# A change to a kernel

A Trainium2 kernel in Tile for eight cores. Each change is traced through the code before it is run; then its result is given, and at the end why.

## The inputs

From the reference program:

~~~python
kernel_name = 'mk_flamingo_gated_d1_seqx_r4_5b9086'
~~~

The reference program's inputs, by name, type and shape, before any split over the cores:

~~~text
x: bfloat16 [4, 512, 256]
ctx_1024: bfloat16 [4, 512, 256]
g_xattn: bfloat16 [1]
g_ffn: bfloat16 [1]
L0_xattn_Wq: bfloat16 [256, 256]
L0_xattn_bq: bfloat16 [256]
L0_xattn_Wk: bfloat16 [256, 256]
L0_xattn_bk: bfloat16 [256]
L0_xattn_Wv: bfloat16 [256, 256]
L0_xattn_bv: bfloat16 [256]
L0_xattn_Wo: bfloat16 [256, 256]
L0_xattn_bo: bfloat16 [256]
L0_ffn_q_node_w: bfloat16 [15, 256]
L0_ffn_q_node_b: bfloat16 [15]
L0_ffn_q_w1: bfloat16 [16, 256, 64]
L0_ffn_q_b1: bfloat16 [16, 64]
L0_ffn_q_w2: bfloat16 [16, 64, 256]
L0_ffn_q_b2: bfloat16 [16, 256]
L0_ffn_k_node_w: bfloat16 [15, 256]
L0_ffn_k_node_b: bfloat16 [15]
L0_ffn_k_w1: bfloat16 [16, 256, 64]
L0_ffn_k_b1: bfloat16 [16, 64]
L0_ffn_k_w2: bfloat16 [16, 64, 256]
L0_ffn_k_b2: bfloat16 [16, 256]
L0_ffn_v_node_w: bfloat16 [15, 256]
L0_ffn_v_node_b: bfloat16 [15]
L0_ffn_v_w1: bfloat16 [16, 256, 64]
L0_ffn_v_b1: bfloat16 [16, 64]
L0_ffn_v_w2: bfloat16 [16, 64, 256]
L0_ffn_v_b2: bfloat16 [16, 256]
~~~

## The kernel

This version passes the check below.

~~~python
from contextlib import ExitStack
import ml_dtypes
import numpy as np
import concourse.bass as bass
from concourse import mybir
from concourse.kernels.custom_comms.operand import DstId, get_peer_info, remote_transfer
from concourse.libnrt import PhysicalAddress, logical_to_physical_core_id
F32 = mybir.dt.float32
F16 = mybir.dt.float16
BF = mybir.dt.bfloat16
ACT = mybir.ActivationFunctionType
ALU = mybir.AluOpType
AX = mybir.AxisListType
BIG = 2.0**100
SHIFT = -16 * float(np.log(2.0))
NODE_POS = {"k": 0, "v": 32, "q": 64}
def input_shard_spec():
    b = ("core_a", "core_b")
    return {"x": (b, None, None), "ctx_1024": (b, None, None)}
def _tree_matrix():
    rows = np.zeros((16, 16), np.float32)
    for leaf in range(16):
        node = leaf + 15
        rights = 0
        while node > 0:
            parent = (node - 1) // 2
            right = node == 2 * parent + 2
            rows[parent, leaf] = 1.0 if right else -1.0
            rights += int(right)
            node = parent
        rows[15, leaf] = -rights
    return rows
def kernel(tc, ins, outs):
    nc = tc.nc
    out = outs[0]
    PE, V, S, G, SP = nc.tensor, nc.vector, nc.scalar, nc.gpsimd, nc.sync
    tree = _tree_matrix()
    bf = ml_dtypes.bfloat16
    def u16(m):
        return np.ascontiguousarray(m).view(np.uint16).reshape(128, -1)
    rm = np.zeros((128, 2), np.float32)
    for h in range(8):
        rm[16 * h : 16 * h + 16, h % 2] = 1.0
    c1 = np.concatenate([u16(np.eye(128).astype(bf)), u16(np.eye(128, dtype=np.float16)), u16(rm)], axis=1)
    c_1 = nc.inline_tensor(c1.view(bf), name="c_1")
    pl = np.zeros((128, 96), np.float16)
    nb = np.zeros((128, 2), bf)
    pm = np.zeros((96, 1024), bf)
    for n in NODE_POS.values():
        pl[n : n + 16, n : n + 16] = tree
        pl[n + 15, n + 16] = 1.0
        nb[n + 15] = 1.0
        pm[n : n + 16] = np.repeat(np.eye(16), 64, axis=1) * -BIG
    c2 = np.zeros((2, 128, 418), np.uint16)
    for p in range(2):
        mt = (np.arange(128)[:, None] <= 2 * np.arange(64)[None, :] + p).astype(bf)
        c2[p] = np.concatenate([u16(mt), u16(pl), u16(nb), u16(np.eye(128, dtype=np.float32))], axis=1)
    c_2 = nc.inline_tensor(c2.view(bf), name="c_2")
    c_pm = nc.inline_tensor(pm, name="c_pm")
    mk = np.zeros((2, 128, 256), np.float32)
    for p in range(2):
        mk[p] = np.where(np.arange(256)[None, :] <= 2 * np.arange(128)[:, None] + p, 0.0, -1e30)
    c_mask = nc.inline_tensor(mk, name="c_mask")
    par = nc.sync.snap(nc.sync.partition_id() % 2)
    para = nc.scalar.snap(nc.scalar.partition_id() % 2)
    with (
        tc.sbuf_pool(name="w", bufs=1) as W,
        tc.sbuf_pool(name="wk", bufs=2) as WK,
        tc.psum_pool(name="ps", bufs=3) as PS,
        tc.psum_pool(name="po", bufs=1) as PO,
    ):
        idle = W.tile([128, 512], BF, name="idle")
        V.memset(idle[:], 0.0)
        kvpeer = W.tile([128, 2, 2, 256], F16, name="kvpeer")
        every = W.tile([128, 2, 8, 256], BF, name="every")
        def sb(shape, dt, name, src=None):
            t = W.tile(shape, dt, name=name)
            if src is not None:
                SP.dma_start(out=t[:], in_=src)
            return t
        wraw = {}
        def loadw(n):
            wraw[n] = sb([128, 2, 256], BF, n + "_raw", ins["L0_xattn_" + n].rearrange("(t p) d -> p t d", p=128))
        cs1 = sb([128, 260], BF, "cs1", c_1[:, :])
        idbf = cs1[:, 0:128]
        id16 = cs1[:, 128:256].bitcast(F16)
        rowm = cs1[:, 256:260].bitcast(F32)
        x_sb = sb([128, 2, 256], BF, "x_sb")
        xv = ins["x"].rearrange("b (t q two) d -> two b q t d", t=2, two=2)
        S.dma_start(out=x_sb[:], in_=xv[bass.ds(para, 1), 0])
        bcb = W.tile([128, 4], BF, name="bcb")
        S.dma_start(out=bcb[:, 0:2], in_=ins["L0_xattn_bq"].rearrange("(t p) -> p t", p=128))
        S.dma_start(out=bcb[:, 2:4], in_=ins["L0_xattn_bk"].rearrange("(t p) -> p t", p=128))
        loadw("Wq")
        loadw("Wk")
        ctx_sb = sb([128, 4, 256], BF, "ctx_sb", ins["ctx_1024"][0].rearrange("(t p) d -> p t d", p=128))
        loadw("Wv")
        warm = W.tile([128, 2], F32, name="warm")
        V.memset(warm[:], 0.0)
        S.activation(warm[:, 0:1], warm[:, 1:2], ACT.Exp)
        bvb = sb([128, 256], BF, "bvb", ins["L0_xattn_bv"][:].unsqueeze(0).to_broadcast([128, 256]))
        gg = W.tile([128, 2], BF, name="gg")
        SP.dma_start(out=gg[:, 0:1], in_=ins["g_xattn"][:].unsqueeze(0).to_broadcast([128, 1]))
        SP.dma_start(out=gg[:, 1:2], in_=ins["g_ffn"][:].unsqueeze(0).to_broadcast([128, 1]))
        bob = sb([128, 256], BF, "bob", ins["L0_xattn_bo"][:].unsqueeze(0).to_broadcast([128, 256]))
        cs2 = sb([128, 418], BF, "cs2")
        SP.dma_start(out=cs2[:], in_=c_2[bass.ds(par, 1)][0])
        maskT = cs2[:, 0:64]
        pleaf = cs2[0:96, 64:160].bitcast(F16)
        nbc = cs2[0:96, 160:161]
        id32 = cs2[:, 162:418].bitcast(F32)
        V.memset(every[:], 0.0)
        loadw("Wo")
        nw_raw = W.tile([96, 256], BF, name="nw_raw")
        V.memset(nw_raw[:], 0.0)
        for n, o in NODE_POS.items():
            SP.dma_start(out=nbc[o : o + 15, :], in_=ins[f"L0_ffn_{n}_node_b"][:].unsqueeze(1))
            SP.dma_start(out=nw_raw[o : o + 15, :], in_=ins[f"L0_ffn_{n}_node_w"][:, :])
        pm_s = sb([96, 1024], BF, "pm_s", c_pm[:, :])
        b2_s = W.tile([96, 3, 256], BF, name="b2_s")
        V.memset(b2_s[:], 0.0)
        w1, w2, w1raw = {}, {}, {}
        for i, (n, o) in enumerate(NODE_POS.items()):
            w1r = sb([128, 16, 128], BF, "w1r" + n, ins[f"L0_ffn_{n}_w1"].rearrange("l (p e) h -> p l (e h)", e=2))
            w1[n] = W.tile([128, 2, 16, 64], BF, name="w1" + n)
            w1raw[n] = w1r
            SP.dma_start(out=pm_s[o + 16 : o + 17, :], in_=ins[f"L0_ffn_{n}_b1"].rearrange("l h -> (l h)").unsqueeze(0))
            SP.dma_start(out=b2_s[o : o + 16, i, :], in_=ins[f"L0_ffn_{n}_b2"][:, :])
            w2[n] = sb([128, 8, 256], BF, "w2" + n, ins[f"L0_ffn_{n}_w2"].rearrange("(m l) h o -> (l h) m o", l=2))
        phalf = W.tile([128, 2], F32, name="phalf")
        G.memset(phalf[:], -0.5)
        shift = W.tile([128, 1], F32, name="shift")
        G.memset(shift[:], SHIFT)
        PT = [W.tile([128, 2 * t + 2, 16, 128], BF, name=f"PT{t}") for t in range(2)]
        for t in range(2):
            G.memset(PT[t][:, 2 * t + 1, :, 0:64], 0.0)
        V16 = W.tile([128, 4, 16, 17], F16, name="V16")
        G.memset(V16[:, :, :, 16:17], 1.0)
        nsel = W.tile([96, 2, 3, 128], F16, name="nsel")
        G.memset(nsel[:], 0.0)
        def ps(dt=F32, n=512):
            return PS.tile([128, n], dt, tag="m", name="m")
        def fill(n, w=256):
            p = ps()
            for _ in range(n):
                PE.matmul(p[:, 0:w], lhsT=idle[:, 0:128], rhs=idle[:, 0:w], start=True, stop=True)
        wT = {}
        def transw(n, copy):
            p = ps(BF, 1024)
            for dc in range(2):
                for oc in range(2):
                    PE.transpose(p[:, dc * 256 + oc * 128 : dc * 256 + (oc + 1) * 128], wraw[n][:, oc, dc * 128 : (dc + 1) * 128], idbf[:])
            wT[n] = W.tile([128, 2, 256], BF, name=n + "_T")
            copy(wT[n][:], p[:, 0:512].rearrange("p (a b) -> p a b", a=2))
        def layernorm(src, dst, t):
            st = WK.tile([128, 6], F32, name="st")
            ag = WK.tile([128, 2], F32, name="ag")
            rs = WK.tile([128, 1], F32, name="rs")
            V.bn_stats(st[:], src[:, t, :])
            V.bn_aggr(ag[:], st[:])
            V.tensor_scalar(rs[:], ag[:, 1:2], 1e-5, None, op0=ALU.add)
            G.tensor_tensor(rs[:], rs[:], phalf[:, 0:1], op=ALU.pow)
            V.tensor_scalar(dst[:, t, :], src[:, t, :], ag[:, 0:1], rs[:, 0:1], op0=ALU.subtract, op1=ALU.mult)
        xn = W.tile([128, 2, 256], F16, name="xn")
        xst = W.tile([128, 2, 6], F32, name="xst")
        xag = W.tile([128, 2, 2], F32, name="xag")
        xrs = W.tile([128, 2], F32, name="xrs")
        bcol = W.tile([128, 4], F32, name="bcol")
        bqm = W.tile([128, 2, 2], F32, name="bqm")
        xnT = W.tile([128, 2, 256], F16, name="xnT")
        Q32 = W.tile([128, 2, 2, 256], F16, name="Q32")
        ctxT = W.tile([128, 2, 512], BF, name="ctxT")
        KT = W.tile([128, 2, 512], F16, name="KT")
        tg = W.tile([128, 2], F32, name="tg")
        xb = W.tile([128, 2, 256], F32, name="xb")
        tgbo = W.tile([128, 256], F32, name="tgbo")
        nbn = W.tile([96, 1], F32, name="nbn")
        def arrange(n, half):
            ls = slice(8 * half, 8 * half + 8)
            G.tensor_copy(w1[n][:, :, ls], w1raw[n][:, ls].rearrange("p l (e h) -> p e l h", e=2))
        def x_norm():
            for t in range(2):
                V.bn_stats(xst[:, t], x_sb[:, t, :])
                V.bn_aggr(xag[:, t], xst[:, t])
            V.tensor_scalar(xrs[:], xag[:, :, 1], 1e-5, None, op0=ALU.add)
            G.tensor_tensor(xrs[:], xrs[:], phalf[:], op=ALU.pow)
        def x_apply(t):
            V.tensor_scalar(xn[:, t, :], x_sb[:, t, :], xag[:, t, 0:1], xrs[:, t : t + 1], op0=ALU.subtract, op1=ALU.mult)
        def ctx_transpose():
            for dc in range(2):
                p = ps(BF, 1024)
                for t in range(4):
                    PE.transpose(p[:, t * 128 : (t + 1) * 128], ctx_sb[:, t, dc * 128 : (dc + 1) * 128], idbf[:])
                (V.tensor_copy if dc else S.copy)(ctxT[:, dc], p[:, 0:512])
        def keys(half, gs):
            hs = slice(half * 256, half * 256 + 256)
            for g in gs:
                p = ps()
                for dc in range(2):
                    PE.matmul(p[:, 0:256], lhsT=wT["Wk"][:, dc, g * 128 : (g + 1) * 128], rhs=ctxT[:, dc, hs], start=dc == 0, stop=dc == 1)
                if half:
                    V.tensor_scalar(KT[:, g, hs], p[:, 0:256], bcol[:, 2 + g : 3 + g], None, op0=ALU.add)
                else:
                    S.activation(KT[:, g, hs], p[:, 0:256], ACT.Identity, bias=bcol[:, 2 + g : 3 + g])
        def qtrans(t):
            ts = slice(t * 128, (t + 1) * 128)
            p = ps(F16, 1024)
            for dc in range(2):
                PE.transpose(p[:, dc * 128 : (dc + 1) * 128], xn[:, t, dc * 128 : (dc + 1) * 128], id16[:])
            V.tensor_copy(xnT[:, :, ts], p[:, 0:256].rearrange("p (a b) -> p a b", a=2))
        def queries(t, g):
            ts = slice(t * 128, (t + 1) * 128)
            p = ps()
            for dc in range(2):
                PE.matmul(p[:, 0:128], lhsT=wT["Wq"][:, dc, g * 128 : (g + 1) * 128], rhs=xnT[:, dc, ts], start=dc == 0, stop=dc == 1)
            if t == 0:
                V.tensor_scalar(Q32[:, g, 0, ts], p[:, 0:128], bcol[:, g : g + 1], rowm[:, 0:1], op0=ALU.add, op1=ALU.mult)
                S.activation(Q32[:, g, 1, ts], p[:, 0:128], ACT.Identity, bias=bqm[:, 1, g : g + 1], scale=rowm[:, 1:2])
            else:
                q = WK.tile([128, 128], F16, name="q16")
                V.tensor_scalar(q[:], p[:, 0:128], bcol[:, g : g + 1], None, op0=ALU.add)
                for hh in range(2):
                    G.tensor_scalar(Q32[:, g, hh, ts], q[:], rowm[:, hh : hh + 1], None, op0=ALU.mult)
        def vals(kbs):
            for kb in kbs:
                p = ps()
                for dc in range(2):
                    PE.matmul(p[:, 0:256], lhsT=ctxT[:, dc, kb * 128 : (kb + 1) * 128], rhs=wT["Wv"][:, dc, :], start=dc == 0, stop=dc == 1)
                V.tensor_tensor(V16[:, kb, :, 0:16], p[:, 0:256].rearrange("p (h d) -> p h d", h=16), bvb[:].rearrange("p (h d) -> p h d", h=16), op=ALU.add)
        idx = {"k": 0, "v": 1, "q": 2}
        O16 = W.tile([128, 2, 256], F16, name="O16")
        x1 = W.tile([128, 2, 256], F32, name="x1")
        z = W.tile([128, 2, 256], F32, name="z")
        zh = W.tile([128, 2, 2, 128], F16, name="zh")
        zl = W.tile([128, 2, 2, 128], F16, name="zl")
        sel = W.tile([96, 2, 128], F16, name="sel")
        nwT = W.tile([128, 2, 96], BF, name="nwT")
        def node_weights():
            p = ps(BF, 1024)
            nwv = nw_raw.rearrange("n (p e) -> n e p", e=2)
            for e in range(2):
                PE.transpose(p[:, e * 96 : (e + 1) * 96], nwv[:, e, :], idbf[0:96, 0:96])
            V.tensor_copy(nwT[:], p[:, 0:192].rearrange("p (a b) -> p a b", a=2))
        def heads(j):
            r, g, hh = j // 4, j // 2 % 2, j % 2
            return 8 * g + 2 * r + hh
        def scores(t, ST, order, aa):
            for kb in order:
                q0 = 128 * t if kb < 2 * t + 1 else 128 * t + 64
                w = 128 * (t + 1) - q0
                for a in aa:
                    s = ST.tile([128, 1024], F32, tag="st", name="st")
                    for g in range(2):
                        for i in range(2):
                            r = 2 * a + i
                            rs = slice(32 * r, 32 * r + 32)
                            c0 = i * 512 + g * 2 * w
                            PE.matmul(s[:, c0 : c0 + 2 * w], lhsT=KT[rs, g, kb * 128 : (kb + 1) * 128], rhs=Q32[rs, g, :, q0 : q0 + w], start=True, stop=True)
                    dst = PT[t][:, kb, 8 * a : 8 * a + 8, 128 - w : 128]
                    src = s.rearrange("p (i x) -> p i x", i=2)[:, :, 0 : 4 * w].rearrange("p i (h q) -> p i h q", h=4)
                    S.activation(dst.rearrange("p (i h) q -> p i h q", i=2), src, ACT.Exp, bias=shift[:, 0:1], scale=0.25)
                    yield
                    if kb >= 2 * t:
                        dd = PT[t][:, kb, 8 * a : 8 * a + 8, (kb - 2 * t) * 64 : (kb - 2 * t) * 64 + 64]
                        V.tensor_tensor(dd, dd, maskT[:].unsqueeze(1).to_broadcast([128, 8, 64]), op=ALU.mult)
                    yield
        rcs = W.tile([128, 2, 16], F32, name="rcs")
        def normalize(t, o):
            V.reciprocal(rcs[:, t], o[:, :, 16])
            V.tensor_tensor(O16[:, t, :].rearrange("p (h d) -> p h d", h=16), o[:, :, 0:16], rcs[:, t].unsqueeze(2).to_broadcast([128, 16, 16]), op=ALU.mult)
        flag = W.tile([1, 1], mybir.dt.int32, name="flag")
        def guard():
            ge = WK.tile([128, 32], F32, name="ge")
            rv = rcs.rearrange("p t h -> p (t h)")
            V.tensor_scalar(ge[:], rv, 2.0**-110, None, op0=ALU.is_ge)
            V.scalar_tensor_tensor(ge[:], rv, 2.0**100, ge[:], op0=ALU.is_le, op1=ALU.mult)
            ok = WK.tile([128, 2], F32, name="ok")
            G.memset(ok[:, 1:2], 1.0)
            V.tensor_reduce(ok[:, 0:1], ge[:], axis=AX.X, op=ALU.min)
            yield
            p = ps()
            PE.matmul(p[0:1, 0:1], lhsT=ok[:, 0:1], rhs=ok[:, 1:2], start=True, stop=True)
            V.tensor_copy(flag[:], p[0:1, 0:1])
            yield
        def attend_with_max():
            mask = W.tile([128, 256], F32, name="mask")
            SP.dma_start(out=mask[:], in_=c_mask[bass.ds(par, 1)][0])
            quad = W.tile([128, 4], F32, name="quad")
            V.memset(quad[:], 0.0)
            for r in range(4):
                V.memset(quad[32 * r : 32 * r + 32, r : r + 1], 1.0)
            with tc.For_i(0, 16) as h:
                g, r, hh = h // 8, h % 8 // 2, h % 2
                qh = WK.tile([128, 256], F16, name="qh")
                qv = Q32.rearrange("p g h q -> p (g h) q")
                V.tensor_copy(qh[:], qv[:, bass.ds(g * 2 + hh, 1)].rearrange("p o q -> p (o q)"))
                m = WK.tile([128, 1], F32, name="mh")
                V.tensor_copy(m[:], quad[:, bass.ds(r, 1)])
                V.tensor_scalar(qh[:], qh[:], m[:, 0:1], None, op0=ALU.mult)
                kh = WK.tile([128, 512], F16, name="kh")
                V.tensor_copy(kh[:], KT[:, bass.ds(g, 1)].rearrange("p o k -> p (o k)"))
                vh = WK.tile([128, 4, 17], F16, name="vh")
                V.tensor_copy(vh[:], V16[:, :, bass.ds(h, 1)].rearrange("p k o d -> p k (o d)"))
                for t in range(2):
                    nk = 256 * (t + 1)
                    p = ps()
                    PE.matmul(p[:, 0:nk], lhsT=qh[:, t * 128 : (t + 1) * 128], rhs=kh[:, 0:nk], start=True, stop=True)
                    s = WK.tile([128, 512], F32, name="s")
                    if t:
                        V.tensor_copy(s[:, 0:256], p[:, 0:256])
                    V.tensor_tensor(s[:, nk - 256 : nk], p[:, nk - 256 : nk], mask[:], op=ALU.add)
                    mx = WK.tile([128, 1], F32, name="mx")
                    V.tensor_reduce(mx[:], s[:, 0:nk], axis=AX.X, op=ALU.max, negate=True)
                    nmx = WK.tile([128, 1], F32, name="nmx")
                    V.tensor_scalar(nmx[:], mx[:], 0.25, None, op0=ALU.mult)
                    P = WK.tile([128, 512], F16, name="P")
                    S.activation(P[:, 0:nk], s[:, 0:nk], ACT.Exp, bias=nmx[:, 0:1], scale=0.25)
                    pt = ps(F16, 1024)
                    for kb in range(nk // 128):
                        PE.transpose(pt[:, kb * 128 : (kb + 1) * 128], P[:, kb * 128 : (kb + 1) * 128], id16[:])
                    Pt = WK.tile([128, 512], F16, name="Pt")
                    S.copy(Pt[:, 0:nk], pt[:, 0:nk])
                    o = PO.tile([128, 16, 17], F32, tag="o", name="o")
                    for kb in range(nk // 128):
                        PE.matmul(o[:, 0, :], lhsT=Pt[:, kb * 128 : (kb + 1) * 128], rhs=vh[:, kb, :], start=kb == 0, stop=kb == nk // 128 - 1)
                    rc = WK.tile([128, 1], F32, name="rc")
                    V.reciprocal(rc[:], o[:, 0, 16:17])
                    V.tensor_scalar(O16[:, t, bass.ds(h * 16, 16)], o[:, 0, 0:16], rc[:, 0:1], None, op0=ALU.mult)
        def values(t, order):
            o = PO.tile([128, 16, 17], F32, tag="o", name="o")
            for n, kb in enumerate(order):
                for j in range(16):
                    PE.matmul(o[:, heads(j), :], lhsT=PT[t][:, kb, j, :], rhs=V16[:, kb, heads(j), :], start=n == 0 and j == 0, stop=n == len(order) - 1 and j == 15, skip_group_check=True)
                    if j % 8 == 7:
                        yield
            normalize(t, o)
            yield
        def project(t):
            yield 3
            OT = WK.tile([128, 2, 128], F16, name="OT")
            p = ps(F16, 1024)
            for dc in range(2):
                PE.transpose(p[:, dc * 128 : (dc + 1) * 128], O16[:, t, dc * 128 : (dc + 1) * 128], id16[:])
            V.tensor_copy(OT[:], p[:, 0:256].rearrange("p (a b) -> p a b", a=2))
            yield 2
            p = ps()
            for dc in range(2):
                PE.matmul(p[:, 0:256], lhsT=OT[:, dc, :], rhs=wT["Wo"][:, dc, :], start=dc == 0, stop=dc == 1)
            V.scalar_tensor_tensor(x1[:, t, :], p[:, 0:256], tg[:, 0:1], xb[:, t, :], op0=ALU.mult, op1=ALU.add)
            layernorm(x1, z, t)
            yield 9
            zv = z[:, t, :].rearrange("n (p e) -> n e p", e=2)
            p = ps()
            for e in range(2):
                PE.transpose(p[:, e * 128 : (e + 1) * 128], zv[:, e, :], id32[:])
            pz = p[:, 0:256].rearrange("p (a b) -> p a b", a=2)
            V.tensor_copy(zh[:, t], pz)
            V.tensor_tensor(zl[:, t], pz, zh[:, t], op=ALU.subtract)
            yield 3
            p = ps()
            for e in range(2):
                PE.matmul(p[0:96, 0:128], lhsT=nwT[:, e, :], rhs=zh[:, t, e, :], start=e == 0, stop=False)
            yield 2
            for e in range(2):
                PE.matmul(p[0:96, 0:128], lhsT=nwT[:, e, :], rhs=zl[:, t, e, :], start=False, stop=e == 1)
            bits = WK.tile([96, 128], F16, name="bits")
            V.tensor_scalar(bits[:], p[0:96, 0:128], nbn[:, 0:1], None, op0=ALU.is_ge)
            yield 2
            p = ps()
            PE.matmul(p[0:96, 0:128], lhsT=pleaf[:], rhs=bits[:], start=True, stop=True)
            for n, o in NODE_POS.items():
                V.tensor_scalar(nsel[o : o + 32, t, idx[n], :], p[o : o + 32, 0:128], 0.0, None, op0=ALU.not_equal)
            V.tensor_scalar(sel[:, t, :], p[0:96, 0:128], 0.0, None, op0=ALU.is_equal)
        KV2 = [W.tile([128, 2, 256], F16, name=f"KV2_{t}") for t in range(2)]
        Q2 = W.tile([128, 2, 2, 128], F16, name="Q2")
        evac = [0]
        def relu(dst, src):
            evac[0] += 1
            if evac[0] % 2:
                V.tensor_scalar(dst, src, 0.0, None, op0=ALU.max)
            else:
                S.activation(dst, src, ACT.Relu)
        hpool = []
        def hidden(n, t, hT):
            for half in range(2):
                p = hpool[0].tile([128, 512], F32, tag="h", name="h")
                for mm in range(4):
                    m = 4 * half + mm
                    sl = p[:, mm * 128 : (mm + 1) * 128]
                    for e in range(2):
                        PE.matmul(sl, lhsT=w1[n][:, e, 2 * m : 2 * m + 2, :].rearrange("p l h -> p (l h)"), rhs=zh[:, t, e, :], start=e == 0, stop=False)
                    PE.matmul(sl, lhsT=pm_s[:, m * 128 : (m + 1) * 128], rhs=nsel[:, t, idx[n], :], start=False, stop=True)
                    if mm == 3:
                        relu(hT[:, 4 * half : 4 * half + 4, :], p.rearrange("p (a b) -> p a b", a=4))
                    yield
        def leaves(n, t, hT):
            i = idx[n]
            p = ps()
            if n == "v":
                for m in range(8):
                    PE.matmul(p[:, 0:256], lhsT=hT[:, m, :], rhs=w2[n][:, m, :], start=m == 0, stop=False)
                    if m % 2:
                        yield
                PE.matmul(p[:, 0:256], lhsT=sel[:, t, :], rhs=b2_s[:, i, :], start=False, stop=True)
                V.tensor_copy(KV2[t][:, 1, :], p[:, 0:256])
            else:
                for oc in range(2):
                    sl = p[:, oc * 128 : (oc + 1) * 128]
                    for m in range(8):
                        PE.matmul(sl, lhsT=w2[n][:, m, oc * 128 : (oc + 1) * 128], rhs=hT[:, m, :], start=m == 0, stop=False)
                        if m % 4 == 3:
                            yield
                    PE.matmul(sl, lhsT=b2_s[:, i, oc * 128 : (oc + 1) * 128], rhs=sel[:, t, :], start=False, stop=True)
                if n == "k":
                    V.tensor_copy(KV2[t][:, 0, :], p[:, 0:256])
                else:
                    V.tensor_copy(Q2[:, t], p[:, 0:256].rearrange("p (a b) -> p a b", a=2))
        pend = [None]
        def second():
            if pend[0] is not None and next(pend[0], "end") == "end":
                pend[0] = None
        def pipeline(work, flush=True):
            for n, t, hT in work:
                g = hidden(n, t, hT)
                for c in range(8):
                    next(g)
                    if c == 7:
                        next(g, None)
                    yield
                    for _ in range(2 if c >= 4 else 0):
                        if pend[0] is not None:
                            second()
                            yield
                while pend[0] is not None:
                    second()
                    yield
                pend[0] = leaves(n, t, hT)
            while flush and pend[0] is not None:
                second()
                yield
        def new_hT():
            return WK.tile([128, 8, 128], F16, name="hT", bufs=6)
        def merge(main, side):
            for n in side:
                for _ in range(n):
                    next(main, None)
            for _ in main:
                pass
        fin = W.tile([128, 2, 256], BF, name="fin")
        hctx = ExitStack()
        with tc.collective(replica_groups=[list(range(8))], shared_outs=[kvpeer[:], every[:]], sems=4) as cc:
            def send(to, mask_n, sem, src, dst_of):
                for arm in tc.SwitchCoreId([mybir.EngineType.Pool], n=128):
                    rank = arm.logical % 8
                    base = arm.logical - rank
                    peer = PhysicalAddress.from_phys(logical_to_physical_core_id(base + to(rank), arm.node_id_4, trn_type="TRN2"))
                    info = get_peer_info(arm.pa, peer)
                    eng = [e for e in range(16) if info.peer_dma_mask >> e & 1][:mask_n]
                    cc.remote_dma_fused(
                        [remote_transfer(dst_ids=[DstId(rid=peer.rid, pnc=peer.pnc)], dma_engine_mask=sum(1 << e for e in eng), remote_sem=cc.sems[sem].sem, src=src, dst=dst_of(rank))]
                    )
            with tc.manual_schedule(engines={mybir.EngineType.PE, mybir.EngineType.Activation, mybir.EngineType.DVE, mybir.EngineType.Pool}):
                fill(11)
                transw("Wq", S.copy)
                x_norm()
                V.tensor_copy(bcol[:], bcb[:])
                for c in range(2):
                    V.tensor_scalar(bqm[:, c], bcol[:, 0:2], rowm[:, c : c + 1], None, op0=ALU.mult)
                fill(3)
                transw("Wk", S.copy)
                ctx_transpose()
                x_apply(0)
                fill(2)
                keys(0, (0,))
                qtrans(0)
                fill(2)
                queries(0, 0)
                queries(0, 1)
                keys(0, (1,))
                x_apply(1)
                S.activation(tg[:], gg[:], ACT.Tanh)
                G.tensor_scalar(nbn[:], nbc, -1.0, None, op0=ALU.mult)
                with tc.psum_pool(name="st", bufs=2) as ST:
                    order = [0, 2, 3, 1]
                    v0, v1 = values(0, [0, 1]), values(1, order)
                    pj = project(0)
                    def go(g, n=1):
                        for _ in range(n):
                            next(g, None)
                    def xbias(t):
                        if t == 0:
                            G.tensor_scalar(tgbo[:], bob[:], tg[:, 0:1], None, op0=ALU.mult)
                        G.tensor_tensor(xb[:, t, :], tgbo[:], x_sb[:, t, :], op=ALU.add)
                    s0a, s0b = scores(0, ST, [0, 1], (0,)), scores(0, ST, [0, 1], (1,))
                    s1 = [scores(1, ST, order, (a,)) for a in range(2)]
                    go(s0a)
                    go(s0b)
                    qtrans(1)
                    transw("Wv", V.tensor_copy)
                    fill(2)
                    queries(1, 0)
                    queries(1, 1)
                    go(s0a)
                    fill(2)
                    go(s0a)
                    vals((0, 1))
                    go(s0b)
                    keys(1, (0,))
                    go(s0b)
                    xbias(0)
                    fill(2)
                    keys(1, (1,))
                    go(v0, 2)
                    go(s1[0])
                    go(s0a)
                    go(s0b)
                    fill(2)
                    go(v0, 3)
                    go(s1[1])
                    transw("Wo", V.tensor_copy)
                    vals((2,))
                    go(pj, 2)
                    go(s1[0])
                    vals((3,))
                    fill(2)
                    go(s1[0])
                    arrange("k", 0)
                    go(pj)
                    go(s1[1])
                    go(s1[1])
                    node_weights()
                    fill(3)
                    go(s1[0])
                    go(s1[0])
                    xbias(1)
                    go(v1, 2)
                    go(pj)
                    arrange("k", 1)
                    go(s1[1])
                    go(s1[1])
                    go(pj)
                    go(v1, 2)
                    go(pj)
                    go(s1[0])
                    go(s1[0])
                    go(pj)
                    go(s1[1])
                    go(s1[1])
                    arrange("v", 0)
                    arrange("v", 1)
                    go(v1, 2)
                    go(v1, 3)
                H = hctx.enter_context(tc.psum_pool(name="h", bufs=4))
                hpool.append(H)
                p1, gd = project(1), guard()
                def before():
                    yield next(p1)
                    step = next(p1)
                    next(gd)
                    yield step
                    next(p1)
                    arrange("q", 0)
                    arrange("q", 1)
                    yield 4
                    next(gd)
                hk, hv = new_hT(), new_hT()
                merge(pipeline([("k", 0, hk), ("v", 0, hv)], flush=False), before())
            safe = nc.values_load(flag[0:1, 0:1], min_val=0, max_val=128)
            with tc.If(safe < 128):
                attend_with_max()
                for t in range(2):
                    again = project(t)
                    for _ in range(8 if t == 0 else 3):
                        next(again, None)
                for g in (hidden("k", 0, hk), leaves("k", 0, hk), hidden("v", 0, hv)):
                    for _ in g:
                        pass
            with tc.manual_schedule(engines={mybir.EngineType.PE, mybir.EngineType.Activation, mybir.EngineType.DVE, mybir.EngineType.Pool}):
                def after():
                    yield 1
                    for _ in range(3):
                        yield next(p1, 0)
                merge(pipeline([("q", 0, new_hT())], flush=False), after())
                for _ in p1:
                    pass
                for _ in pipeline([("k", 1, new_hT()), ("v", 1, new_hT())]):
                    pass
            hctx.close()
            send(lambda r: r ^ 1, 16, 0, KV2[0][:], lambda r: kvpeer[:, 0])
            send(lambda r: r ^ 1, 16, 1, KV2[1][:], lambda r: kvpeer[:, 1])
            cc.wait_inc(cc.sems[0], 16, acquire=[kvpeer[:, 0]])
            cc.wait_inc(cc.sems[1], 16, acquire=[kvpeer[:, 1]])
            kv = [KV2[0][:], KV2[1][:], kvpeer[:, 0], kvpeer[:, 1]]
            def softmax2(t):
                p = ps()
                for j in range(4):
                    for oc in range(2):
                        PE.matmul(p[:, j * 128 : (j + 1) * 128], lhsT=Q2[:, t, oc, :], rhs=kv[j][:, 0, oc * 128 : (oc + 1) * 128], start=oc == 0, stop=oc == 1)
                mx = WK.tile([128, 1], F32, name="mx2")
                V.tensor_reduce(mx[:], p[:], axis=AX.X, op=ALU.max, negate=True)
                nmx = WK.tile([128, 1], F32, name="nmx2")
                V.tensor_scalar(nmx[:], mx[:], 0.0625, None, op0=ALU.mult)
                P2 = WK.tile([128, 512], F16, name="P2")
                den = WK.tile([128, 1], F32, name="den2")
                S.activation(P2[:], p[:], ACT.Exp, bias=nmx[:, 0:1], scale=0.0625, accum_out=den[:, 0:1])
                yield
                pt = ps(F16, 1024)
                for j in range(4):
                    PE.transpose(pt[:, j * 128 : (j + 1) * 128], P2[:, j * 128 : (j + 1) * 128], id16[:])
                PT2 = WK.tile([128, 512], F16, name="PT2")
                for hh in range(2):
                    hs = slice(hh * 256, (hh + 1) * 256)
                    (V.tensor_copy if hh else S.copy)(PT2[:, hs], pt[:, hs])
                rs = WK.tile([128, 1], F32, name="rs2")
                V.reciprocal(rs[:], den[:])
                rt = WK.tile([128, 1], F32, name="rt2")
                V.tensor_tensor(rt[:], rs[:], tg[:, 1:2], op=ALU.mult)
                yield
                po = ps()
                for j in range(4):
                    PE.matmul(po[:, 0:256], lhsT=PT2[:, j * 128 : (j + 1) * 128], rhs=kv[j][:, 1, :], start=j == 0, stop=j == 3)
                V.scalar_tensor_tensor(fin[:, t, :], po[:, 0:256], rt[:, 0:1], x1[:, t, :], op0=ALU.mult, op1=ALU.add)
                yield
            with tc.manual_schedule(engines={mybir.EngineType.PE}), tc.psum_pool(name="h2", bufs=2) as H:
                hpool[0] = H
                s0, s1 = softmax2(0), softmax2(1)
                next(s0)
                for _ in pipeline([("q", 1, new_hT())]):
                    pass
                next(s1)
                next(s0)
                next(s0)
                next(s1)
                next(s1)
            ov = out.rearrange("b (t q two) d -> t q b (two d)", t=2, two=2)
            for t in range(2):
                send(lambda r: 0, 8, 2 + t, fin[:, t, :], lambda r: every[:, t, r, :])
            ov = out.rearrange("b (t q two) d -> t q b (two d)", t=2, two=2)
            for t in range(2):
                for arm in tc.SwitchCoreId([mybir.EngineType.Pool], n=128):
                    if arm.logical % 8 == 0:
                        cc.wait_inc(cc.sems[2 + t], 64, acquire=[every[:, t]])
                SP.dma_start(out=ov[t], in_=every[:, t].rearrange("q (b two) d -> q b (two d)", two=2))
~~~

## The check

Each version is built for the chip and then run in the instruction-level simulator with its race detector on. The run must end, and the outputs must be finite and agree with the reference within bounds. A version can fail by a data race, a semaphore race, a deadlock, NaN or inf, wrong values, a read of memory that it has not written, or a refusal by the build. The simulator fills memory that was never written with NaN and refuses most reads of bytes that still belong to an earlier tile. Tile gives a tile its slot at its first write; tiles of one tag take their slots in the order in which the code first writes them, while other ready work may be reordered; a deadlock over slots is found when the kernel is built. The race detector takes semaphore waits and drains, with what follows from them, as order. Queue order serves between TensorE's matmuls and transposes, except in the row-tile case below; on another engine it does not order a compute instruction's write after an earlier compute instruction's read, whatever the distance. It also counts as data races, when nothing orders them, two engines on one PSUM bank and 32-partition quadrant, reads included; two matmuls from different row tiles of one tiling mode into one bank and quadrant; and two Pool instructions in which different Q7 cores both read or both write the same 16 partitions, the cores being counted from each operand's start partition. A wait on an engine's compute instruction covers its earlier compute instructions. Most reads of SBUF or PSUM bytes last written under another tensor's name are refused, padding included.

## Change 1, to the kernel above

~~~diff
--- before.py
+++ after.py
@@ -61,8 +61,7 @@
     for p in range(2):
         mk[p] = np.where(np.arange(256)[None, :] <= 2 * np.arange(128)[:, None] + p, 0.0, -1e30)
     c_mask = nc.inline_tensor(mk, name="c_mask")
-    par = nc.sync.snap(nc.sync.partition_id() % 2)
-    para = nc.scalar.snap(nc.scalar.partition_id() % 2)
+    par = nc.scalar.snap(nc.scalar.partition_id() % 2)
     with (
         tc.sbuf_pool(name="w", bufs=1) as W,
         tc.sbuf_pool(name="wk", bufs=2) as WK,
@@ -87,10 +86,16 @@
         rowm = cs1[:, 256:260].bitcast(F32)
         x_sb = sb([128, 2, 256], BF, "x_sb")
         xv = ins["x"].rearrange("b (t q two) d -> two b q t d", t=2, two=2)
-        S.dma_start(out=x_sb[:], in_=xv[bass.ds(para, 1), 0])
+        S.dma_start(out=x_sb[:], in_=xv[bass.ds(par, 1), 0])
         bcb = W.tile([128, 4], BF, name="bcb")
         S.dma_start(out=bcb[:, 0:2], in_=ins["L0_xattn_bq"].rearrange("(t p) -> p t", p=128))
         S.dma_start(out=bcb[:, 2:4], in_=ins["L0_xattn_bk"].rearrange("(t p) -> p t", p=128))
+        cs2 = sb([128, 418], BF, "cs2")
+        S.dma_start(out=cs2[:], in_=c_2[bass.ds(par, 1)][0])
+        maskT = cs2[:, 0:64]
+        pleaf = cs2[0:96, 64:160].bitcast(F16)
+        nbc = cs2[0:96, 160:161]
+        id32 = cs2[:, 162:418].bitcast(F32)
         loadw("Wq")
         loadw("Wk")
         ctx_sb = sb([128, 4, 256], BF, "ctx_sb", ins["ctx_1024"][0].rearrange("(t p) d -> p t d", p=128))
@@ -98,35 +103,41 @@
         warm = W.tile([128, 2], F32, name="warm")
         V.memset(warm[:], 0.0)
         S.activation(warm[:, 0:1], warm[:, 1:2], ACT.Exp)
+        nw_raw = W.tile([96, 256], BF, name="nw_raw")
+        V.memset(nw_raw[:], 0.0)
+        b2_s = W.tile([96, 3, 256], BF, name="b2_s")
+        V.memset(b2_s[:], 0.0)
+        V.memset(every[:], 0.0)
+        w1, w2, w1raw = {}, {}, {}
+        def load1(n):
+            w1raw[n] = sb([128, 16, 128], BF, "w1r" + n, ins[f"L0_ffn_{n}_w1"].rearrange("l (p e) h -> p l (e h)", e=2))
+            w1[n] = W.tile([128, 2, 16, 64], BF, name="w1" + n)
+        def load2(n):
+            w2[n] = sb([128, 8, 256], BF, "w2" + n, ins[f"L0_ffn_{n}_w2"].rearrange("(m l) h o -> (l h) m o", l=2))
+        def loadb(i, n):
+            o = NODE_POS[n]
+            SP.dma_start(out=pm_s[o + 16 : o + 17, :], in_=ins[f"L0_ffn_{n}_b1"].rearrange("l h -> (l h)").unsqueeze(0))
+            SP.dma_start(out=b2_s[o : o + 16, i, :], in_=ins[f"L0_ffn_{n}_b2"][:, :])
+        load1("k")
         bvb = sb([128, 256], BF, "bvb", ins["L0_xattn_bv"][:].unsqueeze(0).to_broadcast([128, 256]))
         gg = W.tile([128, 2], BF, name="gg")
         SP.dma_start(out=gg[:, 0:1], in_=ins["g_xattn"][:].unsqueeze(0).to_broadcast([128, 1]))
-        SP.dma_start(out=gg[:, 1:2], in_=ins["g_ffn"][:].unsqueeze(0).to_broadcast([128, 1]))
         bob = sb([128, 256], BF, "bob", ins["L0_xattn_bo"][:].unsqueeze(0).to_broadcast([128, 256]))
-        cs2 = sb([128, 418], BF, "cs2")
-        SP.dma_start(out=cs2[:], in_=c_2[bass.ds(par, 1)][0])
-        maskT = cs2[:, 0:64]
-        pleaf = cs2[0:96, 64:160].bitcast(F16)
-        nbc = cs2[0:96, 160:161]
-        id32 = cs2[:, 162:418].bitcast(F32)
-        V.memset(every[:], 0.0)
         loadw("Wo")
-        nw_raw = W.tile([96, 256], BF, name="nw_raw")
-        V.memset(nw_raw[:], 0.0)
+        load2("k")
+        for n, o in NODE_POS.items():
+            SP.dma_start(out=nw_raw[o : o + 15, :], in_=ins[f"L0_ffn_{n}_node_w"][:, :])
         for n, o in NODE_POS.items():
             SP.dma_start(out=nbc[o : o + 15, :], in_=ins[f"L0_ffn_{n}_node_b"][:].unsqueeze(1))
-            SP.dma_start(out=nw_raw[o : o + 15, :], in_=ins[f"L0_ffn_{n}_node_w"][:, :])
+        load1("v")
         pm_s = sb([96, 1024], BF, "pm_s", c_pm[:, :])
-        b2_s = W.tile([96, 3, 256], BF, name="b2_s")
-        V.memset(b2_s[:], 0.0)
-        w1, w2, w1raw = {}, {}, {}
-        for i, (n, o) in enumerate(NODE_POS.items()):
-            w1r = sb([128, 16, 128], BF, "w1r" + n, ins[f"L0_ffn_{n}_w1"].rearrange("l (p e) h -> p l (e h)", e=2))
-            w1[n] = W.tile([128, 2, 16, 64], BF, name="w1" + n)
-            w1raw[n] = w1r
-            SP.dma_start(out=pm_s[o + 16 : o + 17, :], in_=ins[f"L0_ffn_{n}_b1"].rearrange("l h -> (l h)").unsqueeze(0))
-            SP.dma_start(out=b2_s[o : o + 16, i, :], in_=ins[f"L0_ffn_{n}_b2"][:, :])
-            w2[n] = sb([128, 8, 256], BF, "w2" + n, ins[f"L0_ffn_{n}_w2"].rearrange("(m l) h o -> (l h) m o", l=2))
+        loadb(0, "k")
+        load2("v")
+        loadb(1, "v")
+        load1("q")
+        load2("q")
+        loadb(2, "q")
+        SP.dma_start(out=gg[:, 1:2], in_=ins["g_ffn"][:].unsqueeze(0).to_broadcast([128, 1]))
         phalf = W.tile([128, 2], F32, name="phalf")
         G.memset(phalf[:], -0.5)
         shift = W.tile([128, 1], F32, name="shift")
@@ -208,19 +219,16 @@
             for dc in range(2):
                 PE.transpose(p[:, dc * 128 : (dc + 1) * 128], xn[:, t, dc * 128 : (dc + 1) * 128], id16[:])
             V.tensor_copy(xnT[:, :, ts], p[:, 0:256].rearrange("p (a b) -> p a b", a=2))
-        def queries(t, g):
+        def queries(t, g, on_act=False):
             ts = slice(t * 128, (t + 1) * 128)
             p = ps()
             for dc in range(2):
                 PE.matmul(p[:, 0:128], lhsT=wT["Wq"][:, dc, g * 128 : (g + 1) * 128], rhs=xnT[:, dc, ts], start=dc == 0, stop=dc == 1)
-            if t == 0:
-                V.tensor_scalar(Q32[:, g, 0, ts], p[:, 0:128], bcol[:, g : g + 1], rowm[:, 0:1], op0=ALU.add, op1=ALU.mult)
-                S.activation(Q32[:, g, 1, ts], p[:, 0:128], ACT.Identity, bias=bqm[:, 1, g : g + 1], scale=rowm[:, 1:2])
-            else:
-                q = WK.tile([128, 128], F16, name="q16")
-                V.tensor_scalar(q[:], p[:, 0:128], bcol[:, g : g + 1], None, op0=ALU.add)
-                for hh in range(2):
-                    G.tensor_scalar(Q32[:, g, hh, ts], q[:], rowm[:, hh : hh + 1], None, op0=ALU.mult)
+            for hh in range(2):
+                if on_act:
+                    S.activation(Q32[:, g, hh, ts], p[:, 0:128], ACT.Identity, bias=bqm[:, hh, g : g + 1], scale=rowm[:, hh : hh + 1])
+                else:
+                    V.tensor_scalar(Q32[:, g, hh, ts], p[:, 0:128], bcol[:, g : g + 1], rowm[:, hh : hh + 1], op0=ALU.add, op1=ALU.mult)
         def vals(kbs):
             for kb in kbs:
                 p = ps()
@@ -244,26 +252,22 @@
         def heads(j):
             r, g, hh = j // 4, j // 2 % 2, j % 2
             return 8 * g + 2 * r + hh
-        def scores(t, ST, order, aa):
-            for kb in order:
-                q0 = 128 * t if kb < 2 * t + 1 else 128 * t + 64
-                w = 128 * (t + 1) - q0
-                for a in aa:
-                    s = ST.tile([128, 1024], F32, tag="st", name="st")
-                    for g in range(2):
-                        for i in range(2):
-                            r = 2 * a + i
-                            rs = slice(32 * r, 32 * r + 32)
-                            c0 = i * 512 + g * 2 * w
-                            PE.matmul(s[:, c0 : c0 + 2 * w], lhsT=KT[rs, g, kb * 128 : (kb + 1) * 128], rhs=Q32[rs, g, :, q0 : q0 + w], start=True, stop=True)
-                    dst = PT[t][:, kb, 8 * a : 8 * a + 8, 128 - w : 128]
-                    src = s.rearrange("p (i x) -> p i x", i=2)[:, :, 0 : 4 * w].rearrange("p i (h q) -> p i h q", h=4)
-                    S.activation(dst.rearrange("p (i h) q -> p i h q", i=2), src, ACT.Exp, bias=shift[:, 0:1], scale=0.25)
-                    yield
-                    if kb >= 2 * t:
-                        dd = PT[t][:, kb, 8 * a : 8 * a + 8, (kb - 2 * t) * 64 : (kb - 2 * t) * 64 + 64]
-                        V.tensor_tensor(dd, dd, maskT[:].unsqueeze(1).to_broadcast([128, 8, 64]), op=ALU.mult)
-                    yield
+        def score(t, kb, a, ST):
+            q0 = 128 * t if kb < 2 * t + 1 else 128 * t + 64
+            w = 128 * (t + 1) - q0
+            s = ST.tile([128, 1024], F32, tag="st", name="st")
+            for g in range(2):
+                for i in range(2):
+                    r = 2 * a + i
+                    rs = slice(32 * r, 32 * r + 32)
+                    c0 = i * 512 + g * 2 * w
+                    PE.matmul(s[:, c0 : c0 + 2 * w], lhsT=KT[rs, g, kb * 128 : (kb + 1) * 128], rhs=Q32[rs, g, :, q0 : q0 + w], start=True, stop=True)
+            dst = PT[t][:, kb, 8 * a : 8 * a + 8, 128 - w : 128]
+            src = s.rearrange("p (i x) -> p i x", i=2)[:, :, 0 : 4 * w].rearrange("p i (h q) -> p i h q", h=4)
+            S.activation(dst.rearrange("p (i h) q -> p i h q", i=2), src, ACT.Exp, bias=shift[:, 0:1], scale=0.25)
+        def causal(t, kb, a):
+            dd = PT[t][:, kb, 8 * a : 8 * a + 8, (kb - 2 * t) * 64 : (kb - 2 * t) * 64 + 64]
+            V.tensor_tensor(dd, dd, maskT[:].unsqueeze(1).to_broadcast([128, 8, 64]), op=ALU.mult)
         rcs = W.tile([128, 2, 16], F32, name="rcs")
         def normalize(t, o):
             V.reciprocal(rcs[:, t], o[:, :, 16])
@@ -284,7 +288,7 @@
             yield
         def attend_with_max():
             mask = W.tile([128, 256], F32, name="mask")
-            SP.dma_start(out=mask[:], in_=c_mask[bass.ds(par, 1)][0])
+            S.dma_start(out=mask[:], in_=c_mask[bass.ds(par, 1)][0])
             quad = W.tile([128, 4], F32, name="quad")
             V.memset(quad[:], 0.0)
             for r in range(4):
@@ -471,82 +475,68 @@
                 ctx_transpose()
                 x_apply(0)
                 fill(2)
-                keys(0, (0,))
+                keys(0, (0, 1))
                 qtrans(0)
                 fill(2)
                 queries(0, 0)
-                queries(0, 1)
-                keys(0, (1,))
+                queries(0, 1, True)
                 x_apply(1)
-                S.activation(tg[:], gg[:], ACT.Tanh)
-                G.tensor_scalar(nbn[:], nbc, -1.0, None, op0=ALU.mult)
+                S.activation(tg[:, 0:1], gg[:, 0:1], ACT.Tanh)
                 with tc.psum_pool(name="st", bufs=2) as ST:
-                    order = [0, 2, 3, 1]
-                    v0, v1 = values(0, [0, 1]), values(1, order)
+                    v0, v1 = values(0, [0, 1]), values(1, [0, 2, 3, 1])
                     pj = project(0)
                     def go(g, n=1):
                         for _ in range(n):
                             next(g, None)
-                    def xbias(t):
-                        if t == 0:
-                            G.tensor_scalar(tgbo[:], bob[:], tg[:, 0:1], None, op0=ALU.mult)
+                    score(0, 0, 0, ST)
+                    G.tensor_scalar(tgbo[:], bob[:], tg[:, 0:1], None, op0=ALU.mult)
+                    for t in range(2):
                         G.tensor_tensor(xb[:, t, :], tgbo[:], x_sb[:, t, :], op=ALU.add)
-                    s0a, s0b = scores(0, ST, [0, 1], (0,)), scores(0, ST, [0, 1], (1,))
-                    s1 = [scores(1, ST, order, (a,)) for a in range(2)]
-                    go(s0a)
-                    go(s0b)
+                    arrange("k", 0)
+                    score(0, 0, 1, ST)
+                    transw("Wv", V.tensor_copy)
                     qtrans(1)
-                    transw("Wv", V.tensor_copy)
                     fill(2)
+                    score(0, 1, 0, ST)
                     queries(1, 0)
                     queries(1, 1)
-                    go(s0a)
+                    causal(0, 0, 0)
+                    vals((0, 1))
+                    score(0, 1, 1, ST)
+                    causal(0, 0, 1)
+                    keys(1, (0, 1))
+                    go(v0, 2)
+                    score(1, 0, 0, ST)
+                    causal(0, 1, 0)
                     fill(2)
-                    go(s0a)
-                    vals((0, 1))
-                    go(s0b)
-                    keys(1, (0,))
-                    go(s0b)
-                    xbias(0)
-                    fill(2)
-                    keys(1, (1,))
-                    go(v0, 2)
-                    go(s1[0])
-                    go(s0a)
-                    go(s0b)
-                    fill(2)
+                    score(1, 0, 1, ST)
+                    causal(0, 1, 1)
                     go(v0, 3)
-                    go(s1[1])
                     transw("Wo", V.tensor_copy)
                     vals((2,))
+                    score(1, 2, 0, ST)
                     go(pj, 2)
-                    go(s1[0])
                     vals((3,))
-                    fill(2)
-                    go(s1[0])
-                    arrange("k", 0)
                     go(pj)
-                    go(s1[1])
-                    go(s1[1])
+                    G.tensor_scalar(nbn[:], nbc, -1.0, None, op0=ALU.mult)
+                    arrange("k", 1)
+                    arrange("v", 0)
+                    score(1, 2, 1, ST)
                     node_weights()
                     fill(3)
-                    go(s1[0])
-                    go(s1[0])
-                    xbias(1)
+                    go(v1, 2)
+                    score(1, 3, 0, ST)
+                    causal(1, 2, 0)
+                    go(pj)
+                    score(1, 3, 1, ST)
+                    causal(1, 2, 1)
                     go(v1, 2)
                     go(pj)
-                    arrange("k", 1)
-                    go(s1[1])
-                    go(s1[1])
+                    score(1, 1, 0, ST)
+                    causal(1, 3, 0)
                     go(pj)
-                    go(v1, 2)
-                    go(pj)
-                    go(s1[0])
-                    go(s1[0])
-                    go(pj)
-                    go(s1[1])
-                    go(s1[1])
-                    arrange("v", 0)
+                    score(1, 1, 1, ST)
+                    causal(1, 3, 1)
                     arrange("v", 1)
                     go(v1, 2)
                     go(v1, 3)
@@ -559,6 +549,7 @@
                     next(gd)
                     yield step
                     next(p1)
+                    S.activation(tg[:, 1:2], gg[:, 1:2], ACT.Tanh)
                     arrange("q", 0)
                     arrange("q", 1)
                     yield 4
~~~

### Trace

1. The diff, hunk by hunk.
- `par` is now snapped on `nc.scalar`, and `para` is gone.
- The x load indexes with `par` on S. `cs2` and its views (`maskT`, `pleaf`, `nbc`, `id32`) move earlier, loaded by `S.dma_start`.
- `nw_raw`, `b2_s` and `every` are memset earlier. Loads are split into `load1`, `load2`, `loadb`; the `gg[:, 1:2]` load goes last.
- `queries` gains `on_act`; both halves of `Q32` come straight from PSUM, and `q16` with its G multiplies disappears.
- `scores` becomes `score` and `causal`, plain functions over the `st` tag and `PT`.
- The mask load in `attend_with_max` moves to S.
- The first manual schedule is rewritten: orders of `keys`, `queries`, `score`, `causal`, `go(v0)`, `go(v1)`, `go(pj)`, `arrange`, `nbn`, `xb`.
- `tg` is written in two halves, the second inside `before()`.

2. `par` as a scalar-engine value. Does another engine still use it? Uses: `xv[bass.ds(par, 1), 0]`, `c_2[bass.ds(par, 1)]`, `c_mask[bass.ds(par, 1)]`. All three are now `S.dma_start`. No `para` remains in the printed code. Closed.

3. Loads. `loadb` names `pm_s`, whose assignment `pm_s = sb([96, 1024], ...)` precedes `loadb(0, "k")`. The indices 0, 1, 2 for k, v, q match `idx`. `b2_s` is memset before its row loads, and `nw_raw` before its rows. The `nbc[o : o + 15, :]` loads overwrite a column of `cs2` after the S load in program order, and Tile tracks that write-after-write. `w1[n]` is written by `arrange`: k 0 early, k 1 and v 0 after the third segment of `pj`, v 1 before the `h` pool, and q in `before()`. Each precedes the `hidden` that reads it.

4. `tg` and `gg`. `S.activation(tg[:, 0:1], gg[:, 0:1], ACT.Tanh)` comes before `tgbo` and before `project`, which read `tg[:, 0:1]`. `tg[:, 1:2]` is read only in `softmax2`, long after `before()` has been run to its end by `merge`. `xb` for both t is written before any `project`. Closed.

5. `queries`. For `(0, 1, True)` the two activations compute `p*rowm + bqm[:, hh, g]`, with `bqm[:, c] = bcol*rowm`. That equals the V form `(p + bcol)*rowm`. The [128,1] operands are float32 and legal. One engine reads each PSUM tile. `bqm` is written for both c before the call. Closed.

6. Masks against `values`. v0's trips: `go(v0, 2)` covers kb 0, j 0–7 and 8–15, after `causal(0, 0, 0)` and `causal(0, 0, 1)`. `go(v0, 3)` covers kb 1 and `normalize`, after `causal(0, 1, 0)` and `causal(0, 1, 1)`. For v1 the order is [0, 2, 3, 1]. Its first `go(v1, 2)` takes kb 0, scored by then. Its second takes kb 2, after `causal(1, 2, 0)` and `causal(1, 2, 1)`. Its third takes kb 3, after `causal(1, 3, 0)` and `causal(1, 3, 1)`. `go(v1, 3)` takes kb 1, needing both `score(1, 1, *)`, then normalizes. KT half 1 is complete at `keys(1, (0, 1))`, before `score(1, 2, 0, ST)`. `vals((2,))` and `vals((3,))` precede their uses. Closed.

7. Slots. Could the fixed engine orders form a cycle over `m` (3), `st` (2) or `o` (1)? Each `score` is evacuated by its own Exp in the same call. v0's `o` is released by `normalize(0, o)` in `go(v0, 3)`, before v1's first matmul. The only `m` tile held across a yield in the new main part is `pj`'s node accumulation; between its two halves stand only `score(1, 1, 0, ST)` (tag `st`) and `causal(1, 3, 0)`. Every dependency points backwards in the written order, which the engine orders keep. No deadlock is visible.

8. `project(0)` as a generator: how many `next` calls does it need? Its yields are `yield 3`, `yield 2`, `yield 9`, `yield 3`, `yield 2`, `yield 2`, and then a tail without a yield. By call:
- call 1: nothing, stops at `yield 3`;
- call 2: `OT` transposes;
- call 3: `Wo` matmul, `x1`, layernorm;
- call 4: z transposes, `zh`, `zl`;
- call 5: `nwT` with `zh`;
- call 6: `nwT` with `zl`, `bits`;
- call 7: `pleaf` matmul, the three `nsel` writes and `V.tensor_scalar(sel[:, t, :], ...)`.

Seven are needed.

9. How many are made? Before: `go(pj, 2)` and five single `go(pj)`, seven. After: `go(pj, 2)`; one after `vals((3,))`; one after `causal(1, 2, 0)`; one after the second `go(v1, 2)`; one after `causal(1, 3, 0)`. That is six. The hunk deletes two of the old singles near the end and adds one. Does anything else drive `pj`? `before()` and `after()` use `p1 = project(1)`; the fallback builds its own `again = project(t)`. No printed line steps `pj` after the `st` pool closes. Call 7 for t = 0 never runs, so its instructions are never emitted on the ordinary path.

10. What reads the missing results? `hidden("k", 0, hk)` reads `nsel[:, 0, 0, :]`. `G.memset(nsel[:], 0.0)` gives it zeros, so the leaf penalty is not applied and every leaf remains selected; that alone would be finite and wrong. `leaves("k", 0, hk)` runs as `pend[0]` during `hidden("v", 0, hv)` and issues `PE.matmul(sl, lhsT=b2_s[...], rhs=sel[:, t, :], ...)` with t = 0. `sel = W.tile([96, 2, 128], F16, name="sel")` has no memset.

11. Could some other write fill `sel[:, 0, :]` first? `project(1)` writes `sel[:, 1, :]`, and that in its seventh call. In `before()` it gets three calls, so that write falls in the later schedule. The fallback's `project(0)` does write `sel[:, 0, :]`, but it lies under `tc.If(safe < 128)` and after the first `pipeline`. So the matmul of `leaves("k", 0, hk)` reads `sel` before any write to that tile at all. The simulator's memory there is unwritten (NaN) or belonged to nothing under that name.

12. Rest, briefly. `guard` reads `rcs` after both `normalize` calls. `nbn` is written before call 6 reads it. The Pool instructions added start at partition 0, as their operands do. SBUF use does not grow: `q16` is removed.

13. Weighing. The missing seventh step is fixed in the emitted code, so it happens on every schedule. The first consumer with unwritten bytes is the `b2_s` matmul with `sel[:, 0, :]`. The zero `nsel` would only show as wrong values at the final comparison, and a NaN in the output would come after the read itself. Less certain is whether the builder already objects to a tile read before its first write; either way the cause is a read of never-written memory. The forecast is failure by that read.

Verdict before the run: it reads memory that it has not written, or goes out of bounds (chance of passing: 3 in 100).

### Result

The version read memory that it had not written, or went out of bounds.

~~~text
concourse.bass_interp.WorkerFailure: Worker process crashed during simulation: 1 (exit code 1), 2 (exit code 1), 3 (exit code 1), 4 (exit code 1), 5 (exit code 1), 6 (exit code 1), 7 (exit code 1), 8 (exit code 1)
Worker 1 raised RuntimeError: Attempt to read data for sbuf tensor sel_206 (id: 59) accessed memory that's uninitialized
(The other workers' errors are in this exception's `raised`, and on stderr.)
~~~

## Trying a fix

Steps 8 to 11 found this fault: `pj` gets six of its seven calls, so `sel[:, 0, :]` is never written on the ordinary path. The message reports that tile as uninitialized `sel_206` (id 59), from worker 1 of eight crashed. The seventh `go(pj)` must precede `pipeline`.

~~~diff
--- before.py
+++ after.py
@@ -538,4 +538,5 @@
                     score(1, 1, 1, ST)
                     causal(1, 3, 1)
+                    go(pj)
                     arrange("v", 1)
                     go(v1, 2)
~~~

The added call emits the `pleaf` matmul, three `nsel` writes and the `sel` write for t = 0 before `hidden` and `leaves` read them. The `bits` tile already exists from call 6. Its `m` tile is acquired and drained inside one call, so no slot cycle arises. The PSUM total stays at eight banks. What remains is a fault in the moved loads or reordered masks that the early crash hid; their orders read sound. Chance of passing: 90 in 100.

The patched version passed the check.

The run confirms the cause: with the seventh call the matmul reads `sel` bytes that have been written, and the check passes; the patched version was not run on a chip. The patch cures the fault and gives up no part of the change. The orders of loads, scores and masks passed together with it, and none was tested alone. The code shows no other generator left short of its calls.

## Why change 1 failed

The deciding rule is in the code: an unstepped generator emits nothing, and `project` does its last part only on the seventh `next`. Before the change `go(pj, 2)` and five single calls made seven, which protected `sel`. By the code a chip would be harmed too: `sel[:, 0, :]` would hold whatever SBUF held, and the zeroed `nsel` would drop both the leaf penalty and the `b1` row (not run).

The trace in hindsight. Steps 8 to 11 decided it, and their counts hold. The message settles the doubt in step 13 about the builder: the program was built, and the simulator refused the read. The second effect, `nsel` left at its memset zeros for t = 0, has the same cause; the patched version does not have it, since the seventh call also writes `nsel`.

To carry over. When a change rewrites a hand-interleaved schedule of generators, count the `next` calls that remain against the yields each generator runs through, plus one where code follows its last yield, as in `project`; `values` and `softmax2` end in a yield and need no extra call. Then check what an unstepped tail would have written.
